# A change to a kernel

A Trainium2 kernel in raw Bass. Each change is traced through the code before it is run; then its result is given, and at the end why.

## The inputs

From the reference program:

~~~python
kernel_name = 'mk_prb_d2_jaxref_r8_04f8fb'
~~~

The reference program's inputs, by name, type and shape:

~~~text
L0_attn_hidden_states: float32 [8, 256, 128]
L0_attn_Wq: float32 [128, 128]
L0_attn_bq: float32 [128]
L0_attn_Wk: float32 [128, 128]
L0_attn_bk: float32 [128]
L0_attn_Wv: float32 [128, 128]
L0_attn_bv: float32 [128]
L0_ffn_router_w: float32 [128, 8]
L0_ffn_router_b: float32 [8]
L0_ffn_w1: float32 [8, 128, 1024]
L0_ffn_b1: float32 [8, 1024]
L0_ffn_w2: float32 [8, 512, 128]
L0_ffn_b2: float32 [8, 128]
L1_attn_Wq: float32 [128, 128]
L1_attn_Wk: float32 [128, 128]
L1_attn_Wv: float32 [128, 128]
L1_attn_Wo: float32 [128, 128]
L1_attn_lambda_q1: float32 [4]
L1_attn_lambda_k1: float32 [4]
L1_attn_lambda_q2: float32 [4]
L1_attn_lambda_k2: float32 [4]
L1_attn_subln_w: float32 [8]
L1_ffn_w_router: float32 [128, 8]
L1_ffn_wi: float32 [8, 128, 512]
L1_ffn_wo: float32 [8, 512, 128]
~~~

## The kernel

This version passes the check below. Parts that the changes do not touch are left out, as marked.

~~~python
import numpy as np
import concourse.bass as bass
from concourse import mybir
from contextlib import ExitStack
F32 = mybir.dt.float32
BF16 = mybir.dt.bfloat16
I32 = mybir.dt.int32
ALU = mybir.AluOpType
ACT = mybir.ActivationFunctionType
AX = mybir.AxisListType
P = 128
NB, SEQ, D = 8, 256, 128
NT = NB * SEQ // P
TPB = SEQ // P
H = 16
HD0 = D // H
HD1 = HD0 // 2
WINDOW = 32
NX = P + WINDOW
E, FF = 8, 512
FC = FF // P
CAP = 64
MT = NT + E - 1
EPS = 1e-5
LAMBDA_INIT = float(0.8 - 0.6 * np.exp(-0.3 * 12))
TERMS = 6
QPART = (0, 0, 0, 1, 1, 2)
KPART = (0, 1, 2, 0, 1, 0)
TERM_RUNS = ((0, 3), (3, 2), (5, 1))
BIG = 1e30
E0_PACE = 0.7
F0 = 2
F1 = 1
E1_PACE = 0.5
GATHER_DELAY = 8
S1 = 1
E0_DELAY = 20
VW = HD0 + 1
VROW = H * VW + 32 - VW
GELU_C = float(np.sqrt(2.0 / np.pi))
GELU_A = 0.044715
class Mark:
    def __init__(self, sem, value):
        self.sem, self.value = sem, value
class Queue:
    def __init__(self, sem):
        self.sem, self.count, self.steps, self.passed = sem, 0, [], {}
    def wait(self, *marks):
        for m in marks:
            if m is None:
                continue
            key = id(m.sem)
            if self.passed.get(key, 0) < m.value:
                self.passed[key] = m.value
                self.steps.append(lambda e, m=m: e.wait_ge(m.sem, m.value))
    def do(self, step):
        self.steps.append(step)
    def mark(self, step):
        self.count += 1
        self.steps.append(lambda e: step(e).then_inc(self.sem, 1))
        return Mark(self.sem, self.count)
    def dma(self, group, step):
        group.n += 16
        self.steps.append(lambda e: step(e).then_inc(group.sem, 16))
    def play(self, engine):
        for step in self.steps:
            step(engine)
class DmaGroup:
    def __init__(self, sem):
        self.sem, self.n = sem, 0
    def done(self):
        return Mark(self.sem, self.n)
class Buffer:
    def __init__(self, ap):
        self.ap, self.free = ap, []
def constants_f32():
    parts = [np.eye(P), np.tile(np.arange(CAP), (P, 1)), np.tile(np.arange(E, 0, -1), (P, 1)),
             np.tile(np.arange(NT) * P, (P, 1)),
             np.tile((np.arange(E)[None, :] <= np.arange(E)[:, None]).ravel(), (P, 1)),
             np.tile(np.arange(MT), (P, 1))]
    return np.concatenate(parts, axis=1).astype(np.float32)
def constants_masks():
    p = np.arange(P)[:, None]
    c = np.arange(NX)[None, :]
    mask = [np.where(np.abs(c - p) <= WINDOW, 0.0, -BIG), np.where(np.abs(c - WINDOW - p) <= WINDOW, 0.0, -BIG)]
    parts = [np.eye(P), (p < np.arange(P)[None, :]), np.ones((P, P))] + mask
    return np.concatenate(parts, axis=1).astype(np.float32)
def build(nc, d):
    ctx = ExitStack()
    with ctx:
        def sb(name, shape, dt=F32):
            return ctx.enter_context(nc.sbuf_tensor(name, shape, dt))
        def sem(name):
            return ctx.enter_context(nc.semaphore(name))
        groups = []
        def group(name):
            groups.append(DmaGroup(sem(name)))
            return groups[-1]
# ... lines 99 to 101 left out
        at = 0
# ... lines 103 to 107 left out
        identb, before, onesb, maskb = cb[:, 0:P], cb[:, P:2 * P], cb[:, 2 * P:3 * P], cb[:, 3 * P:]
# ... lines 109 to 122 left out
        XE = regA[:, 0:4096].rearrange("p (g e c) -> p g e c", e=E, g=NB)
        G = regA[:, 4096:8192].rearrange("p (b f n) -> p b f n", b=2, f=FC)
# ... lines 125 to 133 left out
        xsT = [Buffer(regB[:, 5120 + P * i:5120 + P * (i + 1)]) for i in range(2)]
        tg = [Buffer(regB[:, 5376 + 512 * i:5376 + 512 * (i + 1)]) for i in range(1)]
        ga = [Buffer(regB[:, 5888:6400])]
        gaT = [Buffer(regB[:, 6400:6912])]
        ysb = [Buffer(regB[:, 6912 + P * i:6912 + P * (i + 1)]) for i in range(2)]
        ygat = regB[:, 4608:4608 + NT * P].rearrange("p (t c) -> p t c", c=D)
        bias3 = sb("bias3", [P, 3, 72], BF16)
        biasf = regB[:, 7992:7992 + 144].rearrange("p (k n) -> p k n", k=2)
        Qst = [sb(f"Qst{i}", [P, H, SEQ], BF16)[:, :, :] for i in range(2)]
        Kst = [sb(f"Kst{i}", [P, H, SEQ], BF16)[:, :, :] for i in range(2)]
        Qst.append(xnT[:, :].bitcast(BF16).rearrange("p (h n) -> p h n", h=H))
        Kst.append(xn_tok[:, :, :].bitcast(BF16).rearrange("p t c -> p (t c)").rearrange("p (h n) -> p h n", h=H))
        late_tok = attn_tok[:, 6:16, :].rearrange("p t c -> p (t c)")
        q32s = [Buffer(sb("q32", [P, 512])[:, :]), Buffer(late_tok[:, 0:512])]
        partss = [Buffer(sb("parts", [P, 3, 512], BF16)[:, :, :]),
                  Buffer(late_tok[:, 512:1280].bitcast(BF16).rearrange("p (k n) -> p k n", k=3))]
        V = sb("V", [P, NT, VROW])
        PT = [Buffer(sb(f"PT{i}", [P, 1024])) for i in range(5)]
        OT = [Buffer(sb(f"OT{i}", [P, 512])) for i in range(2)]
        Otok = [Buffer(sb(f"Otok{i}", [P, 2 * TPB, H, VW])) for i in range(2)]
        rec = sb("rec", [P, 2 * TPB * H])
        osc = sb("osc", [P, 2 * TPB * H * HD0])
        sq = sb("sq", [P, TPB * H * HD0])
        ms = sb("ms", [P, TPB * H])
        mbuf = [sb(f"mbuf{i}", [P, TPB, 2 * H]) for i in range(2)]
        M2 = [sb(f"M2{i}", [P, TPB, 2, 2 * H], BF16) for i in range(2)]
        MTs = [Buffer(sb(f"MTs{i}", [64, SEQ], BF16)) for i in range(2)]
        mfree = [[], []]
        stats = sb("stats", [P, NT, 6])
        mv = sb("mv", [P, NT, 2])
# ... lines 164 to 170 left out
        ohf = [sb(f"ohf{k}", [P, NT, E]) for k in range(2)]
        ohb = [sb(f"ohb{k}", [P, NT + 1, E], BF16) for k in range(2)]
        rank = sb("rank", [P, 2 * NT, E])
        cnt = regB[:, 7680:7808].rearrange("p (e t) -> p e t", e=E)
        tiles_of = sb("tiles_of", [P, 2, E])
        posf = sb("posf", [P, NT])
        posi = sb("posi", [P, NT], I32)
        endsc = regB[:, 7808:7808 + MT * E].rearrange("p (t e) -> p t e", e=E)
        tef = sb("tef", [P, MT])
        tei = sb("tei", [P, MT], I32)
        posm = sb("posm", [P, NT, E])
        PS = ctx.enter_context(nc.psum_tensor("PS", [P, 8, 512], F32))
        bankA, bankB = Buffer(PS[:, 0:2, :]), Buffer(PS[:, 2:4, :])
        bankV, bankM, bank6, bank7 = (Buffer(PS[:, i, :]) for i in (4, 5, 6, 7))
        bank_for_ln = [bank7, bankV, bank7, bankV]
        ln_done = {}
        Q6 = [nc.dram_tensor(f"Q6_{L}", (NB // 2, TERMS, D, 2, SEQ), BF16, kind="Internal").ap() for L in range(2)]
        K6 = [nc.dram_tensor(f"K6_{L}", (NB // 2, TERMS, D, 2, SEQ), BF16, kind="Internal").ap() for L in range(2)]
        Mx = [nc.dram_tensor(f"Mx_{L}", (NB, 2, (1, 2)[L] * H, SEQ), BF16, kind="Internal").ap() for L in range(2)]
        B3 = nc.dram_tensor("B3", (3, P, 72), BF16, kind="Internal").ap()
        Xs = nc.dram_tensor("Xs", (MT * P, D), F32, kind="Internal").ap()
        Ys = nc.dram_tensor("Ys", (MT * P, D), F32, kind="Internal").ap()
        g_c, g_w, g_e0, g_e1 = (group(n) for n in ("ld_const", "ld_small", "ld_exp0", "ld_exp1"))
        w_e1 = Mark(g_e1.sem, 32)
        xin = d["x"].rearrange("b (t p) c -> p (b t) c", p=P)
# ... lines 196 to 200 left out
        sp.dma(g_c, lambda e: e.dma_start(cf[:, :], d["cf"]))
        sp.dma(g_c, lambda e: e.dma_start(PT[0].ap[:, 0:3 * P + 2 * NX], d["cb"]))
        for dst, name in ((wsmall[:, :, :], "wsmall"), (wr[:, :, :], "wr"), (rb[:, :], "rb"), (bqk[:, :], "bqk"),
                          (bvb[:, :], "bvb"), (lamv[:, :, :], "lamv"), (subln[:, :], "subln"),
                          (biasf[:, 0, :], "bias")):
            sp.dma(g_w, lambda e, dst=dst, name=name: e.dma_start(dst, d[name]))
        w1_d = d["w1"].rearrange("e p n -> p e n")
        w2_d = d["w2"].rearrange("e (c p) n -> p e c n", p=P)
        loaded, small = g_c.done(), g_w.done()
        pool.do(lambda e: e.memset(lam[:, :], 0.0))
        m_zero = pool.mark(lambda e: e.memset(attn_tok[:, 0:6, :], 0.0))
        m_set = []
# ... lines 213 to 225 left out
        act.wait(loaded)
        consts = act.mark(lambda e: e.copy(cb[:, :], PT[0].ap[:, 0:3 * P + 2 * NX]))
        PT[0].free = [consts]
        for e_ in range(0, E, 2):
            sp.dma(g_e0, lambda e, e_=e_: e.dma_start(w1[:, e_:e_ + 2, :], w1_d[:, e_:e_ + 2, :]))
# ... lines 231 to 269 left out
        def side_by_side(*tasks):
            live = list(tasks)
            while live:
                for t in list(live):
                    if next(t, "end") == "end":
                        live.remove(t)
                yield
        def layer_norm(c, ready, dst_tok, dstT):
            lo, hi = 4 * c, 4 * c + 4
            dve.wait(*ready)
            for i in range(lo, hi):
                a = dve.mark(lambda e, i=i: e.bn_stats(stats[:, i, :], x_tok[:, i, :]))
# ... lines 282 to 294 left out
            bank = bank_for_ln[c % len(bank_for_ln)]
            pe.wait(tok, consts, *bank.free)
            for i in range(4):
                a = pe.mark(lambda e, i=i: e.transpose(bank.ap[:, P * i:P * (i + 1)], dst_tok[:, lo + i, :], ident))
# ... lines 299 to 302 left out
            yield
        def pick_first_max(src, out_f, out_b, ready):
            def bc(t):
                return t.unsqueeze(2).to_broadcast([P, NT, E])
            dve.wait(ready)
            a = dve.mark(lambda e: e.tensor_reduce(mx[:, :], src, AX.X, ALU.max))
            dve.wait(a)
# ... lines 310 to 322 left out
            return a
        def logits(L, c, xT, bank):
            pe.wait(small, ln_done[c][1], *(bank.free if c == 0 else []))
            for i in range(4 * c, 4 * c + 4):
                a = pe.mark(lambda e, i=i: e.matmul(bank.ap[:, E * i:E * (i + 1)], xT[:, P * i:P * (i + 1)],
                                                    wr[:, L, :], start=True, stop=True))
            return a
        def route0():
# ... lines 331 to 336 left out
            bank6.free = [a]
            dve.wait(consts)
            a = yield from pick_first_max(lg[:, :, :], ohf[0][:, :, :], ohb[0][:, 0:NT, :], a)
            yield
# ... lines 341 to 387 left out
        def experts0(te_m, scattered):
            pe.wait(te_m, w_e0, late["bias"], consts)
            loads, reg = {}, {}
            def load(j):
                if j < MT:
                    g = group(f"ld_xs{j}") if j < 4 else loads[j - 4]
                    sp.wait(scattered, *xs[j % 4].free)
                    sp.dma(g, lambda e: e.dma_start(xs[j % 4].ap, Xs[P * j:P * (j + 1), :]))
                    loads[j] = g
                    loads[j, "done"] = g.done()
            def turn(j):
                t = xsT[j % 2]
                pe.wait(loads[j, "done"], *bankM.free)
                a = pe.mark(lambda e: e.transpose(bankM.ap[:, 0:P], xs[j % 4].ap, ident))
                xs[j % 4].free = [a]
                load(j + 4)
                act.wait(a, *t.free)
                bankM.free = [act.mark(lambda e: e.copy(t.ap, bankM.ap[:, 0:P]))]
                reg[j, "xT"] = bankM.free[0]
# ... lines 407 to 423 left out
            def hidden(j):
                t = xsT[j % 2]
                def expert_of(e):
                    reg[j] = e.value_load(tei[0:1, j:j + 1], min_val=0, max_val=E - 1)
                pe.do(expert_of)
                pe.wait(reg[j, "xT"])
                for half, bank in ((1, bank7), (0, bank6)):
                    pe.wait(*bank.free)
                    pe.do(lambda e, half=half, bank=bank: e.matmul(
                        bank.ap, t.ap, w1[:, bass.ds(reg[j], 1), FF * half:FF * (half + 1)], start=True, stop=False))
# ... lines 434 to 446 left out
            def turn_hidden(j):
                pe.wait(reg[j, "g"], *bank7.free)
                for c in range(FC):
                    a = pe.mark(lambda e, c=c: e.transpose(bank7.ap[:, P * c:P * (c + 1)],
                                                           ga[0].ap[:, P * c:P * (c + 1)], ident))
                ga[0].free = [a]
                dve.wait(a, *gaT[0].free)
                gt = dve.mark(lambda e: e.tensor_copy(gaT[0].ap, bank7.ap))
                bank7.free = [gt]
                reg[j, "gT"] = gt
# ... lines 457 to 480 left out
            for c in range(4):
                rows = slice(4 * c, 4 * c + 4)
                dve.wait(st0["gathered", c], *(x_ready.get(i) for i in range(4 * c, 4 * c + 4)))
                a = dve.mark(lambda e, rows=rows: e.tensor_tensor(x_tok[:, rows, :], x_tok[:, rows, :],
                                                                  ygat[:, rows, :], ALU.add))
# ... lines 486 to 494 left out
        x_ready = {}
        def project(L, c, xT, st):
            hd = (HD0, HD1)[L]
            landed = [group(f"terms{L}_{c}_{n}") for n in "qk"]
            def split(which):
# ... lines 500 to 525 left out
                for t, n in TERM_RUNS:
                    src = parts.ap[:, QPART[t]:QPART[t] + 1, :].to_broadcast([P, n, 512]) if which == 0 else (
                        parts.ap[:, 0:n, :])
                    sp.dma(g, lambda e, t=t, n=n, dst=dst, src=src: e.dma_start(
                        dst[c, t:t + n, :, :, :].rearrange("t f b n -> f t (b n)"), src))
                parts.free = [g.done()]
                yield
            yield from side_by_side(split(0), split(1))
            pe.wait(*bankM.free)
            for i in range(4):
                a = pe.mark(lambda e, i=i: e.matmul(bankM.ap[:, P * i:P * (i + 1)],
                                                    xT[:, 512 * c + P * i:512 * c + P * (i + 1)],
                                                    wsmall[:, 3 * L + 2, :], start=True, stop=True))
            st["x_read", c] = a
            vo = V[:, 4 * c:4 * c + 4, 0:H * VW].rearrange("p t (h v) -> p t h v", v=VW)
            dve.wait(a, *(V_read.get(b) for b in (2 * c, 2 * c + 1)))
            for i in range(4):
                vi = bankM.ap[:, P * i:P * (i + 1)].rearrange("p (h v) -> p h v", v=HD0)
                if L == 0:
                    a = dve.mark(lambda e, i=i, vi=vi: e.tensor_tensor(
                        vo[:, i, :, 0:HD0], vi, bvb[:, :].rearrange("p (h v) -> p h v", v=HD0), ALU.add))
                else:
                    a = dve.mark(lambda e, i=i, vi=vi: e.tensor_copy(vo[:, i, :, 0:HD0], vi))
            bankM.free = [a]
            st["V", c] = a
            st["terms", c] = [g.done() for g in landed]
            yield
        V_read = {}
        stack_ready = [None, None, None]
        count = {"pt": 0, "ot": 0, "o": 0, "m": 0}
        def attention(L, st):
            halves = (1, 2)[L]
            rows = TERMS * (HD0, HD1)[L]
            kA = (66, 50)[L]
            kB = kA + 2
            hpu = (2, 1)[L]
            units = H // hpu
            ups = 4 // hpu
            lead = units + (4, 6)[L]
            hh = halves * H
            bankT = (bankM, bankV)[L]
            bankTb = bankT.ap.bitcast(BF16)
            due = {}
            made = []
            groups_of = {}
            def after(slot, step):
                due.setdefault(slot, []).append(step)
            def load_stack(b):
                i = (b + 2 * L) % 3
                key = "stack", i
                g = groups_of.get(key) or group(f"stack{L}_{i}")
                groups_of[key] = g
                sp.wait(*st["terms", b // 2], *stack_ready[i])
                for src, dst in ((Q6[L], Qst[i]), (K6[L], Kst[i])):
                    for r in range(halves):
                        v = src[b // 2, :, :, b % 2, :].rearrange("t (d r h) n -> (t d) r h n", r=halves, h=H)[:, r, :, :]
                        sp.dma(g, lambda e, r=r, dst=dst, v=v: e.dma_start(dst[64 * r:64 * r + rows, :, :], v))
                st["stack", b] = g.done()
            def first(n):
                b, u = divmod(n, units)
                i, Q, K = b % 2, Qst[(b + 2 * L) % 3], Kst[(b + 2 * L) % 3]
                mo = mbuf[i][:, :, 0:hh].rearrange("p q (r h) -> p r q h", r=halves)
                pe.wait(st["stack", b], consts, *bankA.free)
                if L == 0:
                    for s in range(hpu):
                        h = hpu * u + s
                        pe.do(lambda e, s=s: e.matmul(bankA.ap[:, s, 0:2 * NX], identb, maskb, start=True,
                                                      stop=False, skip_group_check=True))
                        for q in range(TPB):
                            k0 = q * (SEQ - NX)
                            a = pe.mark(lambda e, s=s, h=h, q=q, k0=k0: e.matmul(
                                bankA.ap[:, s, NX * q:NX * (q + 1)], Q[0:kA, h, P * q:P * (q + 1)],
                                K[0:kA, h, k0:k0 + NX], start=False, stop=q == 1, skip_group_check=True))
                    src = bankA.ap[:, :, 0:2 * NX].rearrange("p s (q n) -> p s q n", q=2)
                    dst = mbuf[i][:, :, 2 * u:2 * u + 2].rearrange("p q s -> p s q")
                else:
                    for q in range(TPB):
                        for r in range(2):
                            a = pe.mark(lambda e, r=r, q=q: e.matmul(
                                bankA.ap[:, r, SEQ * q:SEQ * (q + 1)], Q[64 * r:64 * r + kA, u, P * q:P * (q + 1)],
                                K[64 * r:64 * r + kA, u, :], start=True, stop=True))
                    src = bankA.ap.rearrange("p r (q n) -> p r q n", q=2)
                    dst = mo[:, :, :, u]
                dve.wait(a, *mfree[i])
                a = dve.mark(lambda e: e.tensor_reduce(dst, src, AX.X, ALU.max))
                bankA.free = [a]
                return a
            def split_max(b, ready):
                i = b % 2
                dve.wait(ready)
                a = dve.mark(lambda e: e.tensor_copy(M2[i][:, :, 0, 0:hh], mbuf[i][:, :, 0:hh]))
                dve.wait(a)
                a = dve.mark(lambda e: e.tensor_tensor(M2[i][:, :, 1, 0:hh], mbuf[i][:, :, 0:hh],
                                                       M2[i][:, :, 0, 0:hh], ALU.subtract))
                mfree[i] = [a]
                return a
            def place_max(b, ready):
                i, t = b % 2, MTs[b % 2]
                pe.wait(ready, *bankT.free)
                for k in range(2):
                    for q in range(TPB):
                        a = pe.mark(lambda e, k=k, q=q: e.transpose(
                            bankTb[32 * k:32 * k + hh, P * q:P * (q + 1)], M2[i][:, q, k, 0:hh], identb))
                dve.wait(a, *t.free)
                for k in range(2):
                    a = dve.mark(lambda e, k=k: e.tensor_copy(t.ap[32 * k:32 * k + hh, :],
                                                              bankTb[32 * k:32 * k + hh, 0:SEQ]))
                bankT.free = [a]
                key = "max", i
                g = groups_of.get(key) or group(f"max{L}_{i}")
                groups_of[key] = g
                sp.wait(a)
                for k in range(2):
                    sp.dma(g, lambda e, k=k: e.dma_start(Mx[L][b, k, :, :], t.ap[32 * k:32 * k + hh, :]))
                sp.wait(g.done())
                Q = Qst[(b + 2 * L) % 3]
                for r in range(halves):
                    sp.dma(g, lambda e, r=r: e.dma_start(Q[64 * r + kA:64 * r + kA + 2, :, :],
                                                         Mx[L][b, :, H * r:H * (r + 1), :]))
                t.free = [g.done()]
                st["max", b] = g.done()
            def second(n):
                b, u = divmod(n, units)
                Q, K = Qst[(b + 2 * L) % 3], Kst[(b + 2 * L) % 3]
                pt = PT[count["pt"] % len(PT)]
                count["pt"] += 1
                pe.wait(st["max", b], *bankB.free)
                if L == 0:
                    for s in range(hpu):
                        h = hpu * u + s
                        pe.do(lambda e, s=s: e.matmul(bankB.ap[:, s, 0:2 * NX], identb, maskb, start=True,
                                                      stop=False, skip_group_check=True))
                        for k in range(TPB):
                            q0 = k * (SEQ - NX)
                            a = pe.mark(lambda e, s=s, h=h, k=k, q0=q0: e.matmul(
                                bankB.ap[:, s, NX * k:NX * (k + 1)], K[0:kB, h, P * k:P * (k + 1)],
                                Q[0:kB, h, q0:q0 + NX], start=False, stop=k == 1, skip_group_check=True))
                    src, w = bankB.ap[:, :, 0:2 * NX], 4 * NX
                else:
                    for k in range(TPB):
                        for r in range(2):
                            a = pe.mark(lambda e, r=r, k=k: e.matmul(
                                bankB.ap[:, r, SEQ * k:SEQ * (k + 1)], K[64 * r:64 * r + kB, u, P * k:P * (k + 1)],
                                Q[64 * r:64 * r + kB, u, :], start=True, stop=True))
                    src, w = bankB.ap, 2 * 512
                if u == units - 1:
                    stack_ready[(b + 2 * L) % 3] = [a]
                    st["last", b] = a
                    if b + 3 < NB:
                        load_stack(b + 3)
                act.wait(a, *pt.free)
                a = act.mark(lambda e: e.activation(pt.ap[:, 0:w].rearrange("p (s n) -> p s n", s=2), src, ACT.Exp))
                bankB.free = [a]
                made.append((pt, a))
            def values(b, grp, mine, slot):
                ot = OT[count["ot"] % 2]
                count["ot"] += 1
                width = SEQ * halves
                pe.wait(st["V", b // 2], *bankV.free, *(m for _, m in mine))
                for k in range(TPB):
                    for c in range(4):
                        pt, _ = mine[c // hpu]
                        h = 4 * grp + c
                        if L == 0:
                            q0 = k * (SEQ - NX)
                            at_ = (c % 2) * 2 * NX + NX * k
                            rhs = pt.ap[:, at_:at_ + NX]
                            out = bankV.ap[32 * c:32 * c + 32, q0:q0 + NX]
                        else:
                            rhs = pt.ap[:, :].rearrange("p (r k n) -> p r k n", r=2, k=2)[:, :, k, :]
                            out = bankV.ap[32 * c:32 * c + 32, :]
                        a = pe.mark(lambda e, k=k, h=h, rhs=rhs, out=out: e.matmul(
                            out, V[:, TPB * b + k, VW * h:VW * h + 32], rhs, start=k == 0, stop=k == 1,
                            skip_group_check=True))
                for pt, _ in mine:
                    pt.free = [a]
                if grp == 3:
                    V_read[b] = a
                act.wait(a, *ot.free)
                a = act.mark(lambda e: e.copy(ot.ap[:, 0:width], bankV.ap[:, 0:width]))
                bankV.free = [a]
                after(slot + 1, lambda: turn(b, grp, ot, a, slot + 1))
            def turn(b, grp, ot, ready, slot):
                nblk = halves * TPB
                o = Otok[(b + L * NB) % 2]
                pe.wait(ready, *bankT.free)
                for k in range(nblk):
                    a = pe.mark(lambda e, k=k: e.transpose(bankT.ap[:, P * k:P * (k + 1)],
# ... lines 714 to 720 left out
                if grp == 3:
                    after(slot + 1, lambda: divide(b, o, a, slot + 1))
            def divide(b, o, ready, slot):
                n = halves * TPB * H
                dve.wait(ready)
                r = dve.mark(lambda e: e.reciprocal(rec[:, 0:n].rearrange("p (k h) -> p k h", h=H),
                                                    o.ap[:, 0:halves * TPB, :, HD0]))
                dve.wait(r)
                num = o.ap[:, 0:halves * TPB, :, 0:HD0].rearrange("p k h v -> p (k h) v")
                rb_ = rec[:, 0:n].unsqueeze(2).to_broadcast([P, n, HD0])
                if L == 0:
                    r = dve.mark(lambda e: e.tensor_tensor(osc[:, 0:SEQ].rearrange("p (k v) -> p k v", v=HD0), num,
                                                           rb_, ALU.mult))
                    o.free = [r]
                    dve.wait(r, *(x_ready.get(TPB * b + t) for t in range(TPB)))
                    xb = x_tok[:, TPB * b:TPB * (b + 1), :].rearrange("p t f -> p (t f)")
                    r = dve.mark(lambda e: e.tensor_tensor(xb, xb, osc[:, 0:SEQ], ALU.add))
                    for t in range(TPB):
                        x_ready[TPB * b + t] = r
                    st["out", b] = r
                    return
                r = dve.mark(lambda e: e.tensor_scalar(rec[:, n // 2:n], rec[:, n // 2:n], lam[:, 13:14], None,
                                                       ALU.mult))
                dve.wait(r)
                m = n // 2 * HD0
                r = dve.mark(lambda e: e.tensor_tensor(osc[:, :].rearrange("p (k v) -> p k v", v=HD0), num, rb_,
                                                       ALU.mult))
                o.free = [r]
                dve.wait(r)
                r = dve.mark(lambda e: e.tensor_tensor(osc[:, 0:m], osc[:, 0:m], osc[:, m:2 * m], ALU.add))
                dve.wait(r)
                r = dve.mark(lambda e: e.tensor_tensor(sq[:, :], osc[:, 0:m], osc[:, 0:m], ALU.mult))
                dve.wait(r)
                r = dve.mark(lambda e: e.tensor_reduce(ms[:, :], sq[:, :].rearrange("p (k v) -> p k v", v=HD0),
                                                       AX.X, ALU.add))
                dve.wait(r)
                r = dve.mark(lambda e: e.tensor_scalar(ms[:, :], ms[:, :], 1.0 / HD0, EPS, ALU.mult, ALU.add))
                pool.wait(r)
                r = pool.mark(lambda e: e.tensor_tensor(ms[:, :], ms[:, :], halfneg[:, :], ALU.pow))
                after(slot + 2, lambda: normed(b, r, slot + 2))
            def normed(b, ready, slot):
                m = TPB * H * HD0
                dve.wait(ready)
                r = dve.mark(lambda e: e.tensor_tensor(
                    sq[:, :].rearrange("p (k v) -> p k v", v=HD0), osc[:, 0:m].rearrange("p (k v) -> p k v", v=HD0),
                    ms[:, :].unsqueeze(2).to_broadcast([P, TPB * H, HD0]), ALU.mult))
                after(slot + 1, lambda: turn_out(b, r))
            def turn_out(b, ready):
                pe.wait(ready, *bankT.free)
                for q in range(TPB):
                    a = pe.mark(lambda e, q=q: e.transpose(bankT.ap[:, P * q:P * (q + 1)],
                                                           sq[:, P * q:P * (q + 1)], ident))
                act.wait(a, *q32s[1].free, *partss[1].free)
                a = act.mark(lambda e: e.copy(attn_tok[:, TPB * b:TPB * (b + 1), :].rearrange("p t f -> p (t f)"),
                                              bankT.ap[:, 0:SEQ]))
                dve.wait(a)
                bankT.free = [a]
                st["out", b] = a
            n, total = -lead, NB * units
            loaded_to = 0
            while n < total or due:
                while loaded_to < min(3, NB) and ("terms", loaded_to // 2) in st and (
                        stack_ready[(loaded_to + 2 * L) % 3] is not None) and (
                        L == 0 or ("clear", (loaded_to + 2) % 3) in st):
                    load_stack(loaded_to)
                    loaded_to += 1
                    yield
                m = n + lead
                if L == 1 and n == 0 and "all" not in st0:
                    yield
                    continue
                if m < total and ("stack", m // units) not in st:
                    yield
                    continue
                if 0 <= n < total:
                    second(n)
                    yield
                if m < total:
                    a = first(m)
                    if m % units == units - 1:
                        s_m = split_max(m // units, a)
                        after(n + 1, lambda b=m // units, s_m=s_m: place_max(b, s_m))
                if 0 <= n < total and n % ups == ups - 1:
                    b, u = divmod(n, units)
                    mine = made[:]
                    made.clear()
                    after(n + 1, lambda b=b, u=u, mine=mine, s_=n + 1: values(b, u // ups, mine, s_))
                for step in due.pop(n, []):
                    step()
                n += 1
                yield
            st["all"] = True
        def route1():
            a = st1["logits", 3]
# ... lines 815 to 818 left out
            dve.wait(a)
            a = dve.mark(lambda e: e.tensor_reduce(mx[:, :], lg[:, :, :], AX.X, ALU.max))
            dve.wait(a)
            mxb = mx[:, :].unsqueeze(2).to_broadcast([P, NT, E])
            a = dve.mark(lambda e: e.tensor_tensor(pr[:, :, :], lg[:, :, :], mxb, ALU.subtract))
            yield
            act.wait(a)
            a = act.mark(lambda e: e.activation(pr[:, :, :], pr[:, :, :], ACT.Exp))
            yield
            dve.wait(a)
            a = dve.mark(lambda e: e.tensor_reduce(mx[:, :], pr[:, :, :], AX.X, ALU.add))
            dve.wait(a)
            a = dve.mark(lambda e: e.reciprocal(mx[:, :], mx[:, :]))
            dve.wait(a)
            a = dve.mark(lambda e: e.tensor_tensor(pr[:, :, :], pr[:, :, :], mxb, ALU.mult))
            a = yield from pick_first_max(lg[:, :, :], ohf[0][:, :, :], ohb[0][:, 0:NT, :], a)
            yield
            dve.wait(a)
            a = dve.mark(lambda e: e.tensor_scalar(tmp8[:, :, :], ohf[0][:, :, :], -BIG, None, ALU.mult))
            dve.wait(a)
            a = dve.mark(lambda e: e.tensor_tensor(lg[:, :, :], lg[:, :, :], tmp8[:, :, :], ALU.add))
            a = yield from pick_first_max(lg[:, :, :], ohf[1][:, :, :], ohb[1][:, 0:NT, :], a)
            ov = [ohb[k][:, 0:NT, :].rearrange("p (g t) e -> p t g e", t=TPB) for k in range(2)]
            pe.wait(a, *bank7.free)
            queue = [(0, 0), (0, 1), (1, 0), (1, 1)]
            for n, (k, t) in enumerate(queue):
                out = bank7.ap[:, 64 * n:64 * n + 64].rearrange("p (g e) -> p g e", e=E)
                pe.do(lambda e, k=k, t=t, out=out, n=n: e.matmul(out, before, ov[k][:, t, :, :], start=True,
                                                               stop=n == 0, skip_group_check=True))
                for m, (k2, t2) in enumerate(queue[:n]):
                    a = pe.mark(lambda e, k2=k2, t2=t2, out=out, m=m, n=n: e.matmul(
# ... lines 850 to 869 left out
        CT = [Buffer(tmpA[:, 2 + k, :]) for k in range(2)]
# ... lines 871 to 873 left out
        def one_hot(i, n, routed):
            b = Dm[n % 2]
            dve.wait(routed, *b.free)
            return b, dve.mark(lambda e, b=b, i=i: e.tensor_tensor(
                b.ap.rearrange("p (e c) -> p e c", e=E), iob,
                posm[:, i, :].unsqueeze(2).to_broadcast([P, E, CAP]), ALU.is_equal))
        def experts1(routed):
            banks = (bank6, bank7)
            n = 0
            for g in range(NB):
                bank = banks[g % 2]
                for t in range(TPB):
                    b, a = one_hot(TPB * g + t, n, routed)
                    n += 1
                    yield
                    pe.wait(a, *bank.free)
                    a = pe.mark(lambda e, g=g, t=t, b=b, bank=bank: e.matmul(
                        bank.ap, xn1_tok[:, TPB * g + t, :], b.ap, start=t == 0, stop=t == 1))
# ... lines 892 to 902 left out
            def hidden(j):
                (e_, f), bank, u = divmod(j, FC), banks[j % 2], gq[j % 2]
                pe.wait(ex, w_e1, *bank.free)
                a = pe.mark(lambda e: e.matmul(bank.ap, wi[:, e_, P * f:P * (f + 1)], XE[:, :, e_, :],
                                               start=True, stop=True))
                act.wait(a, *u.free)
                state[j] = act.mark(lambda e: e.activation(u.ap, bank.ap, ACT.Square, scale=float(np.sqrt(GELU_A))))
            def inner(j):
                bank, u = banks[j % 2], gq[j % 2]
                dve.wait(state[j])
                state[j] = dve.mark(lambda e: e.scalar_tensor_tensor(u.ap, u.ap, 1.0, bank.ap, ALU.add, ALU.mult))
            def tanh(j):
                u = gq[j % 2]
                act.wait(state[j])
                state[j] = act.mark(lambda e: e.activation(u.ap, u.ap, ACT.Tanh, scale=GELU_C))
            def outer(j):
                (e_, f), bank, u = divmod(j, FC), banks[j % 2], gq[j % 2]
                dve.wait(state[j], *gfree[e_ % 2])
                a = dve.mark(lambda e: e.scalar_tensor_tensor(G[:, e_ % 2, f, :], u.ap, 1.0, bank.ap,
                                                              ALU.add, ALU.mult))
                bank.free, u.free = [a], [a]
                state[j] = a
            def result(j):
                e_, f = divmod(j, FC)
                pe.wait(state[j], *(bankM.free if f == 0 else []))
                a = pe.mark(lambda e: e.matmul(bankM.ap, wo[:, e_, f, :], G[:, e_ % 2, f, :],
                                               start=f == 0, stop=f == FC - 1))
                if f == FC - 1:
                    gfree[e_ % 2] = [a]
                    act.wait(a)
                    a = act.mark(lambda e: e.mul(XE[:, :, e_, :], bankM.ap.rearrange("p (g c) -> p g c", g=NB), 0.5))
                    bankM.free = [a]
                    experts1.done = a
# ... lines 936 to 1007 left out
        def run(*tasks):
            live = [[t, n, 0.0] for t, n in tasks]
            while live:
                for entry in list(live):
                    entry[2] += entry[1]
                    while entry[2] >= 1:
                        entry[2] -= 1
                        if next(entry[0], "end") == "end":
                            live.remove(entry)
                            break
        st0, st1 = {}, {}
        g_out = group("store_out")
        stack_ready[0] = stack_ready[1] = list(m_set)
        def projections0():
            for c in range(4):
                while c not in ln_done:
                    yield
                yield from project(0, c, xnT, st0)
        def routing0():
            yield from side_by_side(*(layer_norm(c, [x_in[c]], xn_tok, xnT) for c in range(4)))
            yield from route0()
        def front0():
            yield from side_by_side(routing0(), projections0(), set_up_late())
            te_m, scattered = st0["routed"]
            pool.wait(scattered, *(st0["x_read", c] for c in range(4)), te_m)
            pool.do(lambda e: e.memset(Qst[2], 0.0))
            stack_ready[2] = [pool.mark(lambda e: e.memset(Kst[2], -1.0))]
            yield
        def layer0_experts():
            while "routed" not in st0:
                yield
            for _ in range(E0_DELAY):
                yield
            yield from experts0(*st0["routed"])
        def slowly(task, pause):
            while next(task, "end") != "end":
                for _ in range(1 + pause):
                    yield
        def norms1():
            for c in range(4):
                while ("out", 2 * c + 1) not in st0 or ("added", c) not in st0:
                    yield
                ready = [x_ready[i] for i in range(4 * c, 4 * c + 4)]
                yield from slowly(layer_norm(c, ready, xn1_tok, xnT1), S1)
                st1["normed", c] = True
                st1["logits", c] = logits(1, c, xnT1, bank6)
                yield
        def projections1():
            for c in range(4):
                while ("normed", c) not in st1:
                    yield
                yield from slowly(project(1, c, xnT1, st1), S1)
        def front1():
            yield from side_by_side(norms1(), projections1())
        def clear_stacks():
            for b in (5, 6, 7):
                while ("last", b) not in st0:
                    yield
                i = b % 3
                pool.wait(*stack_ready[i])
                stack_ready[i] = [pool.mark(lambda e, i=i: e.memset(Qst[i][0:64, :, :], 0.0))]
                st1["clear", i] = True
                yield
        def layer1_experts():
            while ("logits", 3) not in st1:
                yield
            routed = yield from route1()
            yield from experts1(routed)
            for b in range(NB):
                yield from combine(b, routed)
# ... lines 1078 to 1083 left out
        def _(e):
            sp.play(e)
        @block.gpsimd
        def _(e):
            pool.play(e)
        @block.vector
        def _(e):
            dve.play(e)
        @block.scalar
        def _(e):
            act.play(e)
        @block.tensor
        def _(e):
            pe.play(e)
def kernel(**inputs):
# ... lines 1099 to 1103 left out
    lay = {
# ... lines 1105 to 1110 left out
        "rb": np.tile(a["L0_ffn_router_b"][None, :], (P, 1)),
        "bqk": np.stack([a["L0_attn_bq"][o0], a["L0_attn_bk"][o0]], axis=1),
        "bvb": np.tile(a["L0_attn_bv"][None, :], (P, 1)),
        "lamv": np.tile(np.stack([a["L1_attn_lambda_q1"], a["L1_attn_lambda_k1"], a["L1_attn_lambda_q2"],
                                  a["L1_attn_lambda_k2"]])[None], (P, 1, 1)),
        "subln": np.tile(a["L1_attn_subln_w"], H)[:, None],
# ... lines 1117 to 1121 left out
    d = {k: nc.dram_tensor(f"in_{k}", v.shape, mybir.dt.from_np(v.dtype), kind="ExternalInput").ap()
         for k, v in lay.items()}
    d["out"] = nc.dram_tensor("out", (NB, SEQ, D), F32, kind="ExternalOutput").ap()
# ... lines 1125 to 1128 left out
~~~

## The check

Each version is built for the chip and then run in the instruction-level simulator with its race detector on. The run must end, and the outputs must be finite and agree with the reference within bounds. A version can fail by a data race, a semaphore race, a deadlock, NaN or inf, wrong values, a read of memory that it has not written, or a refusal by the build. The simulator fills memory that was never written with NaN and refuses most reads of bytes that still belong to an earlier tile. The race detector takes semaphore waits and drains, with what follows from them, as order. Queue order serves between TensorE's matmuls and transposes, except in the row-tile case below; on another engine it does not order a compute instruction's write after an earlier compute instruction's read, whatever the distance. It also counts as data races, when nothing orders them, two engines on one PSUM bank and 32-partition quadrant, reads included; two matmuls from different row tiles of one tiling mode into one bank and quadrant; and two Pool instructions in which different Q7 cores both read or both write the same 16 partitions, the cores being counted from each operand's start partition. A wait on an engine's compute instruction covers its earlier compute instructions. Most reads of SBUF or PSUM bytes last written under another tensor's name are refused, padding included.

## Change 1, to the kernel above

~~~diff
--- before.py
+++ after.py
@@ -32,7 +32,8 @@
 F0 = 2
 F1 = 1
 E1_PACE = 0.5
-GATHER_DELAY = 8
+GATHER_DELAY = 16
+A1_WAIT = 1
 S1 = 1
 E0_DELAY = 20
 VW = HD0 + 1
@@ -180,7 +181,7 @@
         tei = sb("tei", [P, MT], I32)
         posm = sb("posm", [P, NT, E])
         PS = ctx.enter_context(nc.psum_tensor("PS", [P, 8, 512], F32))
-        bankA, bankB = Buffer(PS[:, 0:2, :]), Buffer(PS[:, 2:4, :])
+        bankA, bankB = ([Buffer(PS[:, i + k, :]) for k in range(2)] for i in (0, 2))
         bankV, bankM, bank6, bank7 = (Buffer(PS[:, i, :]) for i in (4, 5, 6, 7))
         bank_for_ln = [bank7, bankV, bank7, bankV]
         ln_done = {}
@@ -570,6 +571,9 @@
             groups_of = {}
             def after(slot, step):
                 due.setdefault(slot, []).append(step)
+            def order(alone):
+                return [(r, t) for r in range(2) for t in range(2)] if alone else [
+                    (r, t) for t in range(2) for r in range(2)]
             def load_stack(b):
                 i = (b + 2 * L) % 3
                 key = "stack", i
@@ -581,34 +585,37 @@
                         v = src[b // 2, :, :, b % 2, :].rearrange("t (d r h) n -> (t d) r h n", r=halves, h=H)[:, r, :, :]
                         sp.dma(g, lambda e, r=r, dst=dst, v=v: e.dma_start(dst[64 * r:64 * r + rows, :, :], v))
                 st["stack", b] = g.done()
-            def first(n):
+            def first(n, alone):
                 b, u = divmod(n, units)
                 i, Q, K = b % 2, Qst[(b + 2 * L) % 3], Kst[(b + 2 * L) % 3]
-                mo = mbuf[i][:, :, 0:hh].rearrange("p q (r h) -> p r q h", r=halves)
-                pe.wait(st["stack", b], consts, *bankA.free)
+                pe.wait(st["stack", b], consts)
+                filled = [None, None]
                 if L == 0:
-                    for s in range(hpu):
+                    for s, bank in enumerate(bankA):
                         h = hpu * u + s
-                        pe.do(lambda e, s=s: e.matmul(bankA.ap[:, s, 0:2 * NX], identb, maskb, start=True,
-                                                      stop=False, skip_group_check=True))
+                        pe.wait(*bank.free)
+                        pe.do(lambda e, bank=bank: e.matmul(bank.ap[:, 0:2 * NX], identb, maskb, start=True,
+                                                            stop=False, skip_group_check=True))
                         for q in range(TPB):
                             k0 = q * (SEQ - NX)
-                            a = pe.mark(lambda e, s=s, h=h, q=q, k0=k0: e.matmul(
-                                bankA.ap[:, s, NX * q:NX * (q + 1)], Q[0:kA, h, P * q:P * (q + 1)],
+                            filled[s] = pe.mark(lambda e, bank=bank, h=h, q=q, k0=k0: e.matmul(
+                                bank.ap[:, NX * q:NX * (q + 1)], Q[0:kA, h, P * q:P * (q + 1)],
                                 K[0:kA, h, k0:k0 + NX], start=False, stop=q == 1, skip_group_check=True))
-                    src = bankA.ap[:, :, 0:2 * NX].rearrange("p s (q n) -> p s q n", q=2)
-                    dst = mbuf[i][:, :, 2 * u:2 * u + 2].rearrange("p q s -> p s q")
+                    w = NX
                 else:
-                    for q in range(TPB):
-                        for r in range(2):
-                            a = pe.mark(lambda e, r=r, q=q: e.matmul(
-                                bankA.ap[:, r, SEQ * q:SEQ * (q + 1)], Q[64 * r:64 * r + kA, u, P * q:P * (q + 1)],
-                                K[64 * r:64 * r + kA, u, :], start=True, stop=True))
-                    src = bankA.ap.rearrange("p r (q n) -> p r q n", q=2)
-                    dst = mo[:, :, :, u]
-                dve.wait(a, *mfree[i])
-                a = dve.mark(lambda e: e.tensor_reduce(dst, src, AX.X, ALU.max))
-                bankA.free = [a]
+                    for r, q in order(alone):
+                        bank = bankA[r]
+                        pe.wait(*bank.free)
+                        filled[r] = pe.mark(lambda e, bank=bank, r=r, q=q: e.matmul(
+                            bank.ap[:, SEQ * q:SEQ * (q + 1)], Q[64 * r:64 * r + kA, u, P * q:P * (q + 1)],
+                            K[64 * r:64 * r + kA, u, :], start=True, stop=True))
+                    w = SEQ
+                for s, bank in enumerate(bankA):
+                    dst = mbuf[i][:, :, (hpu * u + s, H * s + u)[L]]
+                    dve.wait(filled[s], *mfree[i])
+                    a = dve.mark(lambda e, bank=bank, dst=dst: e.tensor_reduce(
+                        dst, bank.ap[:, 0:2 * w].rearrange("p (q n) -> p q n", q=2), AX.X, ALU.max))
+                    bank.free = [a]
                 return a
             def split_max(b, ready):
                 i = b % 2
@@ -644,38 +651,44 @@
                                                          Mx[L][b, :, H * r:H * (r + 1), :]))
                 t.free = [g.done()]
                 st["max", b] = g.done()
-            def second(n):
+            def second(n, alone):
                 b, u = divmod(n, units)
                 Q, K = Qst[(b + 2 * L) % 3], Kst[(b + 2 * L) % 3]
                 pt = PT[count["pt"] % len(PT)]
                 count["pt"] += 1
-                pe.wait(st["max", b], *bankB.free)
+                pe.wait(st["max", b])
+                filled = [None, None]
                 if L == 0:
-                    for s in range(hpu):
+                    for s, bank in enumerate(bankB):
                         h = hpu * u + s
-                        pe.do(lambda e, s=s: e.matmul(bankB.ap[:, s, 0:2 * NX], identb, maskb, start=True,
-                                                      stop=False, skip_group_check=True))
+                        pe.wait(*bank.free)
+                        pe.do(lambda e, bank=bank: e.matmul(bank.ap[:, 0:2 * NX], identb, maskb, start=True,
+                                                            stop=False, skip_group_check=True))
                         for k in range(TPB):
                             q0 = k * (SEQ - NX)
-                            a = pe.mark(lambda e, s=s, h=h, k=k, q0=q0: e.matmul(
-                                bankB.ap[:, s, NX * k:NX * (k + 1)], K[0:kB, h, P * k:P * (k + 1)],
+                            filled[s] = pe.mark(lambda e, bank=bank, h=h, k=k, q0=q0: e.matmul(
+                                bank.ap[:, NX * k:NX * (k + 1)], K[0:kB, h, P * k:P * (k + 1)],
                                 Q[0:kB, h, q0:q0 + NX], start=False, stop=k == 1, skip_group_check=True))
-                    src, w = bankB.ap[:, :, 0:2 * NX], 4 * NX
+                    w = 2 * NX
                 else:
-                    for k in range(TPB):
-                        for r in range(2):
-                            a = pe.mark(lambda e, r=r, k=k: e.matmul(
-                                bankB.ap[:, r, SEQ * k:SEQ * (k + 1)], K[64 * r:64 * r + kB, u, P * k:P * (k + 1)],
-                                Q[64 * r:64 * r + kB, u, :], start=True, stop=True))
-                    src, w = bankB.ap, 2 * 512
+                    for r, k in order(alone):
+                        bank = bankB[r]
+                        pe.wait(*bank.free)
+                        filled[r] = pe.mark(lambda e, bank=bank, r=r, k=k: e.matmul(
+                            bank.ap[:, SEQ * k:SEQ * (k + 1)], K[64 * r:64 * r + kB, u, P * k:P * (k + 1)],
+                            Q[64 * r:64 * r + kB, u, :], start=True, stop=True))
+                    w = 2 * SEQ
                 if u == units - 1:
-                    stack_ready[(b + 2 * L) % 3] = [a]
-                    st["last", b] = a
+                    stack_ready[(b + 2 * L) % 3] = [filled[1]]
+                    st["last", b] = filled[1]
                     if b + 3 < NB:
                         load_stack(b + 3)
-                act.wait(a, *pt.free)
-                a = act.mark(lambda e: e.activation(pt.ap[:, 0:w].rearrange("p (s n) -> p s n", s=2), src, ACT.Exp))
-                bankB.free = [a]
+                act.wait(*pt.free)
+                for s, bank in enumerate(bankB):
+                    act.wait(filled[s])
+                    a = act.mark(lambda e, s=s, bank=bank: e.activation(pt.ap[:, w * s:w * (s + 1)],
+                                                                        bank.ap[:, 0:w], ACT.Exp))
+                    bank.free = [a]
                 made.append((pt, a))
             def values(b, grp, mine, slot):
                 ot = OT[count["ot"] % 2]
@@ -742,27 +755,30 @@
                 r = dve.mark(lambda e: e.tensor_scalar(rec[:, n // 2:n], rec[:, n // 2:n], lam[:, 13:14], None,
                                                        ALU.mult))
                 dve.wait(r)
-                m = n // 2 * HD0
                 r = dve.mark(lambda e: e.tensor_tensor(osc[:, :].rearrange("p (k v) -> p k v", v=HD0), num, rb_,
                                                        ALU.mult))
                 o.free = [r]
+                after(slot + 1, lambda: difference(b, r, slot + 1))
+            half = TPB * H * HD0
+            def difference(b, ready, slot):
+                dve.wait(ready)
+                r = dve.mark(lambda e: e.tensor_tensor(osc[:, 0:half], osc[:, 0:half], osc[:, half:2 * half], ALU.add))
                 dve.wait(r)
-                r = dve.mark(lambda e: e.tensor_tensor(osc[:, 0:m], osc[:, 0:m], osc[:, m:2 * m], ALU.add))
-                dve.wait(r)
-                r = dve.mark(lambda e: e.tensor_tensor(sq[:, :], osc[:, 0:m], osc[:, 0:m], ALU.mult))
-                dve.wait(r)
+                r = dve.mark(lambda e: e.tensor_tensor(sq[:, :], osc[:, 0:half], osc[:, 0:half], ALU.mult))
+                after(slot + 1, lambda: mean_square(b, r, slot + 1))
+            def mean_square(b, ready, slot):
+                dve.wait(ready)
                 r = dve.mark(lambda e: e.tensor_reduce(ms[:, :], sq[:, :].rearrange("p (k v) -> p k v", v=HD0),
                                                        AX.X, ALU.add))
                 dve.wait(r)
                 r = dve.mark(lambda e: e.tensor_scalar(ms[:, :], ms[:, :], 1.0 / HD0, EPS, ALU.mult, ALU.add))
                 pool.wait(r)
                 r = pool.mark(lambda e: e.tensor_tensor(ms[:, :], ms[:, :], halfneg[:, :], ALU.pow))
-                after(slot + 2, lambda: normed(b, r, slot + 2))
+                after(slot + 4, lambda: normed(b, r, slot + 4))
             def normed(b, ready, slot):
-                m = TPB * H * HD0
                 dve.wait(ready)
                 r = dve.mark(lambda e: e.tensor_tensor(
-                    sq[:, :].rearrange("p (k v) -> p k v", v=HD0), osc[:, 0:m].rearrange("p (k v) -> p k v", v=HD0),
+                    sq[:, :].rearrange("p (k v) -> p k v", v=HD0), osc[:, 0:half].rearrange("p (k v) -> p k v", v=HD0),
                     ms[:, :].unsqueeze(2).to_broadcast([P, TPB * H, HD0]), ALU.mult))
                 after(slot + 1, lambda: turn_out(b, r))
             def turn_out(b, ready):
@@ -786,6 +802,9 @@
                     loaded_to += 1
                     yield
                 m = n + lead
+                if L == 1 and n < 0 and "all" not in st0:
+                    for _ in range(A1_WAIT):
+                        yield
                 if L == 1 and n == 0 and "all" not in st0:
                     yield
                     continue
@@ -793,10 +812,10 @@
                     yield
                     continue
                 if 0 <= n < total:
-                    second(n)
+                    second(n, m >= total)
                     yield
                 if m < total:
-                    a = first(m)
+                    a = first(m, n < 0)
                     if m % units == units - 1:
                         s_m = split_max(m // units, a)
                         after(n + 1, lambda b=m // units, s_m=s_m: place_max(b, s_m))
~~~

### Trace

1. The hunks, in the diff's order.
- Constants: `GATHER_DELAY` 8 to 16, new `A1_WAIT = 1`.
- PSUM: `bankA` becomes two Buffers on banks 0 and 1, `bankB` two on banks 2 and 3.
- `order(alone)`: lists (r, t) pairs.
- `first`: per-bank waits, matmuls and reduces; `dst` is one column of `mbuf[i]`.
- `second`: per-bank waits and matmuls, two `Exp` activations into halves of `pt`, `stack_ready` and `st["last", b]` from `filled[1]`.
- `divide`: split into `divide`, `difference` and `mean_square`; `normed` comes four slots after the last. Touches `osc`, `sq`, `ms`, `rec`.
- Main loop: one extra yield for L == 1 with n < 0; the flags `m >= total` and `n < 0` are passed.

2. Names and closures. The generator unpacks exactly two lists; `PS` and `i` are closed over and each list is built when taken. Printed uses of `bankA` and `bankB` sit only in `first` and `second`, all converted to loops. `bank`, `s`, `h`, `q`, `k0` and `dst` are bound as lambda defaults. `w` stays a closure but is set once per call, so playback sees the right value. `half` is assigned before any deferred step runs.

3. Shapes in `first`. For L = 0, `w = NX` = 160, so the reduce reads columns 0:320 as (2, 160) and writes [P, 2]. The column is `hpu*u+s`: u = 0 gives 0 and 1, u = 7 gives 14 and 15, as the old slice `2u:2u+2`. For L = 1, w = 256 and the whole 512-column bank is read. The column is `16*s+u`, the same place as the old `(r h)` split at r = s. The last trip u = 15 gives 15 and 31, inside 32. The operands are one PSUM input and an SBUF output on VectorE, which is legal.

4. Could TensorE overwrite a bank that DVE still reads? Unit n leaves `bankA[0].free` at DVE mark v and `bankA[1].free` at v+1. The next unit waits v before writing bank 0. It may then write bank 0 while DVE reads bank 1. Those are separate banks, so there is no collision. `pe.wait(*bank.free)` stands before the first write of bank 1. `passed` drops only waits already made on that queue for an equal or higher value, which is sound. For L = 1 the repeated call at t = 1 adds nothing.

5. Row tiles. In L = 1, r = 0 reads rows 0:50 and r = 1 rows 64:114, so these are different row tiles. `bank = bankA[r]` sends each to its own bank in either order. In `second` the rows are 0:52 and 64:116 and again each r has its own bank. Where layer 0's full-height matmuls and layer 1's share bank 0 or 1, each user waits for the DVE reduce, which waited for the previous matmuls. No call yields midway, so `free` is never stale between the two attention tasks.

6. Is `filled[s]` enough for the reader? With `order(False)` the sequence is (0,0), (1,0), (0,1), (1,1): `filled[0]` is the third mark and `filled[1]` the fourth. With `order(True)` they are the second and fourth. Each is the last write of its bank. In L = 0 the mask matmul has no mark but precedes the two marked ones, and matmuls complete in program order, as the Trainium skill's tensor engine page states. The mask's `start=True` clears only its own bank, so accumulation by the two later matmuls keeps its old meaning.

7. Stack release. `stack_ready[...] = [filled[1]]` must follow every TensorE read of Q and K. In both orders and in L = 0 (s = 1) that is the final matmul of the unit. The DMAs in `load_stack(b + 3)` are therefore ordered after all reads.

8. `second`'s activations. For L = 0, w = 320, writing 0:320 and 320:640; `values` reads `at_ = (c%2)*320 + 160*k`, at most 480:640. For L = 1 the halves are 0:512 and 512:1024, and `r k n` reads r*512 + k*256. `act.wait(*pt.free)` precedes both writes. `made` stores the second activation, and a wait on it covers the first. Bank 2 is freed at the first activation, which is its only reader.

9. `mbuf` and the split maximum. Both reduces wait on `*mfree[i]`, the later read in `split_max`. `first` returns the s = 1 reduce, and `split_max` waits on it, covering all earlier reduces of that batch. Two tasks share `mbuf`. Layer 1's first batch needs `("clear", 2)`, hence layer 0's second of n = 47, while its `first` is at m = 59, in batch 7 on `mbuf[1]`. Layer 1's batch 0 uses `mbuf[0]`, and batch 1 follows 16 slots later. The extra yield moves layer 1 later, away from any overlap.

10. The split of `divide`, L = 1, with divide at slot s. The old m was 64 // 2 * 8 = 256; `half` = 2*16*8 = 256. `difference` runs at s+1, `mean_square` at s+2, `normed` at s+6 and `turn_out` at s+7. The next divide is 16 slots on. All new slots exceed the slot being popped, so no entry of `due` is stranded, and `while n < total or due` drains the tail.

11. Same-engine hazards there. `difference` waits on the multiply writing `osc`; the square waits on the sum; `mean_square` waits on the square; the scale waits on the reduce; Pool waits on the scale; `normed` waits on Pool. Thus `normed`'s write of `sq` is after the reduce's read. For the next batch, writes of `osc`, `sq` and `ms` must follow `normed`'s reads and TensorE's read of `sq`. `turn_out` waits on `normed`, ACT waits on the transposes, and `dve.wait(a)` waits on ACT at s+7, before s+16. `rec` is last read by the multiply that `difference` waits on. The removed `dve.wait(r)` after that multiply reappears as `dve.wait(ready)`.

12. Does another printed step write `osc` or `sq` in the widened gap? Only layer 0's `divide` does, and layer 1 holds at n == 0 until `st0["all"]`, set after layer 0's `due` is empty. The shared `bankT` is `bankV`; each step takes and releases it without a yield, so the later `turn_out` simply meets a newer `free`.

13. Could `turn_out` now hit `late_tok`, tiles 6 to 15 of `attn_tok`? Batch 3 is first to write there, near n = 75, when m is about 97 and stack 6 is loaded, so `terms` 3 exists. `q32s[1].free` and `partss[1].free` are then final. A later slot only helps.

14. Pacing. `GATHER_DELAY` is used in lines left out. Its printed effect is a later `("added", c)`, for which `norms1` polls. Could `load_stack(4)` in layer 1's `second(31)` meet a missing `st["terms", 2]`? Layer 1 starts only after `terms` 0 exists and runs 53 slots from n = -22 to 31, usually two yields each, while projections advance independently. A KeyError would need a spacing between row groups that the printed lines do not suggest, though project's yields are partly hidden. Delaying the whole group shifts layer 1's attention as well.

15. Deadlock. Every wait names a mark already emitted, so playback in emission order always progresses. The A1_WAIT yields are finite per slot. No semaphore is added, and the `max` and `stack` groups keep their old waits, so no new increments mix.

16. Weighing. No fault was found in the printed lines. The riskiest new access is the refill of a single bank while its partner is still being read; `pe.wait(*bank.free)` per bank closes it. The remaining doubt is how the hidden gather code uses the larger delay. The forecast is that the version passes.

Verdict before the run: it passes the check (chance of passing: 88 in 100).

### Result

The version passed the check.

## Why change 1 passed

A near version failed with a data race:

~~~text
PsumBankConflict: PSUM bank conflict (core 0): PE WRITE(PS) and the earlier PE WRITE(PS) both use PSUM bank 0, partitions 0-31, and nothing orders them: the earlier instruction is PE instruction #1534 and engine PE is only synchronized with PE instructions through #1521. PSUM collision: two Tensor Engine matmuls from different row tiles (stationary operands at SBUF partitions 0 and 64, tiling mode 64x128) write the same PSUM bank quadrant (partitions 0-127 and 0-127) without ordering. The PE array runs different row tiles of one tiling mode concurrently; on trn2 this is NRT error 1004 (PSUM_COLLISION) at 4 or more fp32 columns per matmul and silently wrong sums at 1-2 columns.
[cut]
~~~

From that version to this one (the hunks that bear on the fault; 4 others are left out):

~~~diff
--- before.py
+++ after.py
@@ -583,30 +586,34 @@
                         sp.dma(g, lambda e, r=r, dst=dst, v=v: e.dma_start(dst[64 * r:64 * r + rows, :, :], v))
                 st["stack", b] = g.done()
-            def first(n):
+            def first(n, alone):
                 b, u = divmod(n, units)
                 i, Q, K = b % 2, Qst[(b + 2 * L) % 3], Kst[(b + 2 * L) % 3]
                 pe.wait(st["stack", b], consts)
-                for s, bank in enumerate(bankA):
-                    pe.wait(*bank.free)
-                    if L == 0:
+                filled = [None, None]
+                if L == 0:
+                    for s, bank in enumerate(bankA):
                         h = hpu * u + s
+                        pe.wait(*bank.free)
                         pe.do(lambda e, bank=bank: e.matmul(bank.ap[:, 0:2 * NX], identb, maskb, start=True,
                                                             stop=False, skip_group_check=True))
                         for q in range(TPB):
                             k0 = q * (SEQ - NX)
-                            a = pe.mark(lambda e, bank=bank, h=h, q=q, k0=k0: e.matmul(
+                            filled[s] = pe.mark(lambda e, bank=bank, h=h, q=q, k0=k0: e.matmul(
                                 bank.ap[:, NX * q:NX * (q + 1)], Q[0:kA, h, P * q:P * (q + 1)],
                                 K[0:kA, h, k0:k0 + NX], start=False, stop=q == 1, skip_group_check=True))
-                        src = bank.ap[:, 0:2 * NX].rearrange("p (q n) -> p q n", q=2)
-                        dst = mbuf[i][:, :, h]
-                    else:
-                        for r in range(2):
-                            a = pe.mark(lambda e, bank=bank, r=r, q=s: e.matmul(
-                                bank.ap[:, SEQ * r:SEQ * (r + 1)], Q[64 * r:64 * r + kA, u, P * q:P * (q + 1)],
-                                K[64 * r:64 * r + kA, u, :], start=True, stop=True))
-                        src = bank.ap.rearrange("p (r n) -> p r n", r=2)
-                        dst = mbuf[i][:, s, 0:hh].rearrange("p (r h) -> p r h", r=halves)[:, :, u]
-                    dve.wait(a, *mfree[i])
-                    a = dve.mark(lambda e, src=src, dst=dst: e.tensor_reduce(dst, src, AX.X, ALU.max))
+                    w = NX
+                else:
+                    for r, q in order(alone):
+                        bank = bankA[r]
+                        pe.wait(*bank.free)
+                        filled[r] = pe.mark(lambda e, bank=bank, r=r, q=q: e.matmul(
+                            bank.ap[:, SEQ * q:SEQ * (q + 1)], Q[64 * r:64 * r + kA, u, P * q:P * (q + 1)],
+                            K[64 * r:64 * r + kA, u, :], start=True, stop=True))
+                    w = SEQ
+                for s, bank in enumerate(bankA):
+                    dst = mbuf[i][:, :, (hpu * u + s, H * s + u)[L]]
+                    dve.wait(filled[s], *mfree[i])
+                    a = dve.mark(lambda e, bank=bank, dst=dst: e.tensor_reduce(
+                        dst, bank.ap[:, 0:2 * w].rearrange("p (q n) -> p q n", q=2), AX.X, ALU.max))
                     bank.free = [a]
                 return a
@@ -651,31 +658,35 @@
                 count["pt"] += 1
                 pe.wait(st["max", b])
-                act.wait(*pt.free)
-                for s, bank in enumerate(bankB):
-                    pe.wait(*bank.free)
-                    if L == 0:
+                filled = [None, None]
+                if L == 0:
+                    for s, bank in enumerate(bankB):
                         h = hpu * u + s
+                        pe.wait(*bank.free)
                         pe.do(lambda e, bank=bank: e.matmul(bank.ap[:, 0:2 * NX], identb, maskb, start=True,
                                                             stop=False, skip_group_check=True))
                         for k in range(TPB):
                             q0 = k * (SEQ - NX)
-                            a = pe.mark(lambda e, bank=bank, h=h, k=k, q0=q0: e.matmul(
+                            filled[s] = pe.mark(lambda e, bank=bank, h=h, k=k, q0=q0: e.matmul(
                                 bank.ap[:, NX * k:NX * (k + 1)], K[0:kB, h, P * k:P * (k + 1)],
                                 Q[0:kB, h, q0:q0 + NX], start=False, stop=k == 1, skip_group_check=True))
-                        w = 2 * NX
-                    else:
-                        for r in range(2):
-                            a = pe.mark(lambda e, bank=bank, r=r, k=s: e.matmul(
-                                bank.ap[:, SEQ * r:SEQ * (r + 1)], K[64 * r:64 * r + kB, u, P * k:P * (k + 1)],
-                                Q[64 * r:64 * r + kB, u, :], start=True, stop=True))
-                        w = 2 * SEQ
-                    if u == units - 1 and s == 1:
-                        stack_ready[(b + 2 * L) % 3] = [a]
-                        st["last", b] = a
-                        if b + 3 < NB:
-                            load_stack(b + 3)
-                    act.wait(a)
-                    a = act.mark(lambda e, s=s, w=w, bank=bank: e.activation(pt.ap[:, w * s:w * (s + 1)],
-                                                                            bank.ap[:, 0:w], ACT.Exp))
+                    w = 2 * NX
+                else:
+                    for r, k in order(alone):
+                        bank = bankB[r]
+                        pe.wait(*bank.free)
+                        filled[r] = pe.mark(lambda e, bank=bank, r=r, k=k: e.matmul(
+                            bank.ap[:, SEQ * k:SEQ * (k + 1)], K[64 * r:64 * r + kB, u, P * k:P * (k + 1)],
+                            Q[64 * r:64 * r + kB, u, :], start=True, stop=True))
+                    w = 2 * SEQ
+                if u == units - 1:
+                    stack_ready[(b + 2 * L) % 3] = [filled[1]]
+                    st["last", b] = filled[1]
+                    if b + 3 < NB:
+                        load_stack(b + 3)
+                act.wait(*pt.free)
+                for s, bank in enumerate(bankB):
+                    act.wait(filled[s])
+                    a = act.mark(lambda e, s=s, bank=bank: e.activation(pt.ap[:, w * s:w * (s + 1)],
+                                                                        bank.ap[:, 0:w], ACT.Exp))
                     bank.free = [a]
                 made.append((pt, a))
~~~

The easiest break was splitting the two-bank buffers while layer 1's head halves sit on different row tiles: `Q[64 * r:64 * r + kA, ...]` and `K[64 * r:64 * r + kA, ...]` start at partition 0 or 64. This version picks the bank by the same index, `bank = bankA[r]` and `bank = bankB[r]`, so either sequence from `order(alone)` keeps each row tile in its own bank. The parent did so with `bankA.ap[:, r, ...]`.

The near version picked the bank by query or key block (`q=s`, `k=s`) and looped `for r in range(2)` inside it, writing `bank.ap[:, SEQ * r:SEQ * (r + 1)]`. Disjoint columns did not help. The message reports two PE writes to bank 0 with stationary operands at partitions 0 and 64, mode 64x128. Bank 0 is `bankA[0]`, so the pair is likely in layer 1's `first`. `second` had the same pattern in banks 2 and 3; not run.

The rule is in both the message and the Trainium skill's PSUM page: different row tiles may not access one bank at once, and software must order them. That page measured error 1004 on the chip, or silently wrong sums for narrow outputs. Reuse by the next unit is held by `pe.wait(*bank.free)` after the reduce or `Exp` that waited on `filled[s]`.

The trace in hindsight. The forecast was right. Step 5 decided it: each `r` has its own bank in either order. Step 6 rightly counted `filled` as the last write per bank.

Step 13 is false in "near n = 75, when m is about 97": batch 3's last `second` is n = 63, then values 64, turn 65, divide 66, difference 67, mean_square 68, normed 72, turn_out 73, where m = 95. That m asks only for stack 5; the terms 3 marks exist because `load_stack(6)` read them at n = 63, so its conclusion stands.

Step 14 rested on hidden yields of `project`, and steps 14 and 16 on the unseen use of `GATHER_DELAY`. The pass settles both for this build.

To carry over. To carry over: when a multi-bank PSUM buffer is split or its loops reordered, check that matmuls of one tiling mode whose operands start at partitions 0 and 64 still write different banks or different 32-partition quadrants, unless a wait or drain orders them; disjoint columns of one bank and quadrant are not enough.
